# A change to a kernel

A Trainium2 kernel in Tile. Each change is traced through the code before it is run; then its result is given, and at the end why.

## The inputs

From the reference program:

~~~python
kernel_name = 'mk_recurrent_d1_jaxref_r4_1ce301'
~~~

The reference program's inputs, by name, type and shape:

~~~text
L0_attn_x: float32 [2, 2048, 256]
L0_attn_W_qkv: float32 [768, 256]
L0_attn_W_proj: float32 [256, 256]
L0_attn_b_proj: float32 [256]
L0_attn_ln_gamma: float32 [256]
L0_attn_ln_beta: float32 [256]
L0_attn_spatial_centers: float32 [256, 2]
L0_ffn_wqkv: float32 [2, 256, 1536]
L0_ffn_q_scale: float32 [2, 64]
L0_ffn_k_scale: float32 [2, 64]
L0_ffn_wo: float32 [2, 512, 256]
L0_ffn_ln_g: float32 [2, 256]
L0_ffn_ln_b: float32 [2, 256]
L0_ffn_w1: float32 [2, 256, 1364]
L0_ffn_b1: float32 [2, 1364]
L0_ffn_w2: float32 [2, 682, 256]
L0_ffn_b2: float32 [2, 256]
~~~

## The kernel

This version passes the check below.

~~~python
from contextlib import ExitStack
import numpy as np
import concourse.bass as bass
import concourse.tile as tile
from concourse import mybir
from concourse._compat import with_exitstack
from concourse.bass_isa import ReduceOp
from concourse.masks import make_identity
F32 = mybir.dt.float32
AF = mybir.ActivationFunctionType
ALU = mybir.AluOpType
AX = mybir.AxisListType
PSUM = bass.MemoryType.PSUM
B, N, D = 2, 2048, 256
P = 128
NT = N // P
CH = 512
NCH = N // CH
TPC = CH // P
EPS = 1e-5
NG, GH, HD, HP = 4, 4, 16, 32
NC_SP = 256
DEPTH, H2, HD2, INNER = 2, 8, 64, 512
HID = 682
NM = (HID + P - 1) // P
MASKED = -1e30
@with_exitstack
def gated_recurrent_kernel(ctx: ExitStack, tc: tile.TileContext, t: dict, out: bass.AP):
    nc = tc.nc
    xf = t["x"].rearrange("b n d -> (b n) d")
    x_ch = xf.rearrange("(c t p) d -> c p t d", t=TPC, p=P)
    out_ch = out.rearrange("b n d -> (b n) d").rearrange("(c t p) d -> c p t d", t=TPC, p=P)
    const = ctx.enter_context(tc.tile_pool(name="const", bufs=1))
    wpool = ctx.enter_context(tc.tile_pool(name="wpool", bufs=1))
    ident = const.tile([P, P], F32, name="ident")
    make_identity(nc, ident)
    eps_t = const.tile([P, 1], F32, name="eps_t")
    nc.gpsimd.memset(eps_t, EPS)
    mean_w = const.tile([P, P], F32, name="mean_w")
    nc.gpsimd.memset(mean_w, 1.0 / D)
    vecs = const.tile([P, DEPTH, 2 * NM + 6], F32, name="vecs")
    nc.scalar.dma_start(vecs, t["vecs"])
    b2_row = const.tile([P, D], F32, name="b2_row")
    nc.scalar.dma_start(b2_row, t["b2"][DEPTH - 1 : DEPTH, :].to_broadcast([P, D]))
    xA = [const.tile([P, 2, N + 1], F32, name=f"xA{b}") for b in range(B)]
    for b in range(B):
        nc.gpsimd.memset(xA[b][:, :, 0:1], 0.0)
    s_all = const.tile([P, B * NT, D], F32, name="s_all")
    with tc.tile_pool(name="ln", bufs=2) as lp, tc.tile_pool(name="ln1", bufs=1) as lp1, tc.tile_pool(
        name="ln_ps", bufs=4, space=PSUM
    ) as lps:
        gam = lp1.tile([P, D], F32, name="gam")
        nc.scalar.dma_start(gam, t["ln_gamma"][None, :].to_broadcast([P, D]))
        bet = lp1.tile([P, D], F32, name="bet")
        nc.scalar.dma_start(bet, t["ln_beta"][None, :].to_broadcast([P, D]))
        bpr = lp1.tile([P, D], F32, name="bpr")
        nc.scalar.dma_start(bpr, t["b_proj"][None, :].to_broadcast([P, D]))
        nc.vector.tensor_add(bet, bet, bpr)
        def stats(src, c, tag):
            mv = lp.tile([P, TPC, 2], F32, tag=f"mv{tag}", name=f"mv{tag}_{c}")
            for i in range(TPC):
                st = lp.tile([P, 6], F32, tag=f"st{tag}", name=f"st{tag}_{c}_{i}", bufs=4)
                nc.vector.bn_stats(st, src[:, i, :])
                nc.vector.bn_aggr(mv[:, i, :], st)
            rs = lp.tile([P, TPC], F32, tag=f"rs{tag}", name=f"rs{tag}_{c}")
            nc.scalar.activation(rs, mv[:, :, 1], AF.Sqrt, bias=eps_t)
            nc.vector.reciprocal(rs, rs)
            return mv, rs
        for c in range(B * NCH):
            b, cc = divmod(c, NCH)
            xt = lp.tile([P, TPC, D], F32, tag="xt", name=f"xt_{c}", bufs=3)
            nc.sync.dma_start(xt, x_ch[c])
            mv, rs = stats(xt, c, "a")
            xn = lp.tile([P, TPC, D], F32, tag="xn", name=f"xn_{c}")
            for i in range(TPC):
                nc.vector.tensor_scalar(
                    xn[:, i, :], xt[:, i, :], mv[:, i, 0:1], rs[:, i : i + 1], ALU.subtract, ALU.mult
                )
            for k in range(2):
                pt = lps.tile([P, CH], F32, tag="pt", name=f"pt_{c}_{k}")
                for i in range(TPC):
                    nc.tensor.transpose(pt[:, i * P : (i + 1) * P], xn[:, i, k * P : (k + 1) * P], ident)
                nc.scalar.copy(xA[b][:, k, 1 + cc * CH : 1 + (cc + 1) * CH], pt)
            mv, rs = stats(xn, c, "b")
            sl = s_all[:, c * TPC : (c + 1) * TPC, :]
            for i in range(TPC):
                nc.vector.tensor_scalar(
                    sl[:, i, :], xn[:, i, :], mv[:, i, 0:1], rs[:, i : i + 1], ALU.subtract, ALU.mult
                )
            nc.gpsimd.tensor_mul(sl, sl, gam[:, None, :].to_broadcast([P, TPC, D]))
            nc.gpsimd.tensor_add(sl, sl, bet[:, None, :].to_broadcast([P, TPC, D]))
    global_attention(tc, t, xA, s_all, ident)
    ffn_branch(tc, t, wpool, xA, s_all, ident, eps_t, mean_w, vecs, b2_row, x_ch, out_ch)
def spatial_bias(tc, t, pool):
    nc = tc.nc
    bias = pool.tile([P, 2, NC_SP], F32, name="bias")
    bias_last = pool.tile([1, NC_SP], F32, name="bias_last")
    with tc.tile_pool(name="sb", bufs=1) as sp:
        cb = sp.tile([P, NC_SP, 2], F32, name="cb")
        nc.sync.dma_start(
            cb.rearrange("p n c -> p (n c)"),
            t["centers"].rearrange("n c -> (n c)")[None, :].to_broadcast([P, 2 * NC_SP]),
        )
        cp = sp.tile([P, 3, 2], F32, name="cp")
        nc.gpsimd.memset(cp, 0.0)
        nc.sync.dma_start(cp[1:P, 0, :], t["centers"][0 : P - 1, :])
        nc.sync.dma_start(cp[:, 1, :], t["centers"][P - 1 : 2 * P - 1, :])
        nc.sync.dma_start(cp[0:1, 2, :], t["centers"][2 * P - 1 : 2 * P, :])
        dy = sp.tile([P, NC_SP], F32, name="dy")
        for kt in range(3):
            rows = P if kt < 2 else 1
            d = bias[:, kt, :] if kt < 2 else bias_last
            nc.vector.tensor_scalar(d, cb[:rows, :, 0], cp[:rows, kt, 0:1], None, ALU.subtract)
            nc.vector.tensor_mul(d, d, d)
            nc.vector.tensor_scalar(dy[:rows], cb[:rows, :, 1], cp[:rows, kt, 1:2], None, ALU.subtract)
            nc.vector.tensor_mul(dy[:rows], dy[:rows], dy[:rows])
            nc.vector.tensor_add(d, d, dy[:rows])
            nc.scalar.activation(d, d, AF.Sqrt)
        nc.vector.memset(bias[0:1, 0, :], 0.0)
        mx = sp.tile([P, 1], F32, name="mx")
        nc.vector.tensor_reduce(mx, bias.rearrange("p k n -> p (k n)"), AX.X, ALU.max)
        mx1 = sp.tile([1, 1], F32, name="mx1")
        nc.vector.tensor_reduce(mx1, bias_last, AX.X, ALU.max)
        nc.vector.tensor_max(mx[0:1], mx[0:1], mx1)
        mxa = sp.tile([P, 1], F32, name="mxa")
        nc.gpsimd.partition_all_reduce(mxa, mx, P, ReduceOp.max)
        on = sp.tile([P, 1], F32, name="on")
        nc.vector.tensor_scalar(on, mxa, 1e-6, -0.1, ALU.is_gt, ALU.mult)
        co = sp.tile([P, 1], F32, name="co")
        nc.vector.tensor_scalar_max(co, mxa, 1e-6)
        nc.vector.reciprocal(co, co)
        nc.vector.tensor_mul(co, co, on)
        nc.vector.tensor_scalar_mul(bias, bias, co)
        nc.vector.tensor_scalar_mul(bias_last, bias_last, co[0:1])
    return bias, bias_last
def global_attention(tc, t, xA, s_all, ident):
    nc = tc.nc
    with ExitStack() as ctx:
        cp = ctx.enter_context(tc.tile_pool(name="ga_c", bufs=1))
        bias, bias_last = spatial_bias(tc, t, cp)
        p2 = ctx.enter_context(tc.tile_pool(name="ga_2", bufs=2))
        ps_s = ctx.enter_context(tc.tile_pool(name="ps_s", bufs=2, space=PSUM))
        ps_m = ctx.enter_context(tc.tile_pool(name="ps_m", bufs=2, space=PSUM))
        ps_o = ctx.enter_context(tc.tile_pool(name="ps_o", bufs=1, space=PSUM))
        ps_x = ctx.enter_context(tc.tile_pool(name="ps_x", bufs=1, space=PSUM))
        w = {}
        for n in ("wq", "wk", "wv"):
            w[n] = cp.tile([P, 2, NG * P], F32, name=n)
            nc.scalar.dma_start(w[n], t[n])
        wp = cp.tile([P, NG, D], F32, name="wp")
        nc.scalar.dma_start(wp, t["wp"])
        ones = cp.tile([P, 2 * P + 1], F32, name="ones")
        nc.scalar.dma_start(ones, t["ones"])
        sel, ones_row, ones_col = ones[:, :P], ones[:, P : 2 * P], ones[:, 2 * P :]
        negm = [cp.tile([P, TPC * GH, HP], F32, name=f"negm{i}") for i in range(2)]
        for m in negm:
            nc.gpsimd.memset(m, 0.0)
        def prep(b, g):
            gs = slice(g * P, (g + 1) * P)
            qT = p2.tile([P, N], F32, tag="qT", name=f"qT_{b}_{g}")
            kT = p2.tile([P, N], F32, tag="kT", name=f"kT_{b}_{g}")
            v = p2.tile([P, NT, P], F32, tag="v", name=f"v_{b}_{g}")
            for c in range(NCH):
                cs = slice(c * CH, (c + 1) * CH)
                for n, dst in (("wq", qT), ("wk", kT)):
                    ps = ps_m.tile([P, CH], F32, tag="m", name=f"pp_{b}_{g}_{c}_{n}")
                    for k in range(2):
                        nc.tensor.matmul(
                            ps, w[n][:, k, gs], xA[b][:, k, 1 + c * CH : 1 + (c + 1) * CH],
                            start=(k == 0), stop=(k == 1),
                        )
                    if n == "wq":
                        nc.scalar.activation(dst[:, cs], ps, AF.Copy, scale=HD ** -0.5)
                    else:
                        nc.scalar.activation(dst[:, cs], ps, AF.Identity, bias=ones_col)
                ps = ps_m.tile([P, TPC, P], F32, tag="m", name=f"pv_{b}_{g}_{c}")
                for i in range(TPC):
                    at = 1 + c * CH + i * P
                    for k in range(2):
                        nc.tensor.matmul(
                            ps[:, i, :], xA[b][:, k, at : at + P], w["wv"][:, k, gs],
                            start=(k == 0), stop=(k == 1),
                        )
                nc.vector.tensor_add(
                    v[:, c * TPC : (c + 1) * TPC, :], ps, ones_row[:, None, :].to_broadcast([P, TPC, P])
                )
            return qT, kT, v
        def max_steps(u, qT, kT):
            b, g, qc = u
            name = f"{b}_{g}_{qc}"
            mx = p2.tile([P, TPC * GH, NCH], F32, tag="mx", name=f"mx_{name}")
            res = {}
            def group(i, c):
                for j in range(GH):
                    rows = slice(j * HP, (j + 1) * HP)
                    ps = ps_m.tile([P, CH], F32, tag="m", name=f"pm_{name}_{i}_{c}_{j}")
                    at = qc * CH + i * P
                    nc.tensor.matmul(
                        ps, qT[rows, at : at + P], kT[rows, c * CH : (c + 1) * CH], start=True, stop=True
                    )
                    nc.vector.tensor_reduce(mx[:, i * GH + j, c : c + 1], ps, AX.X, ALU.max)
            def last():
                nm = negm[(g * NCH + qc) % 2]
                nc.vector.tensor_reduce(nm[:, :, HD : HD + 1], mx, AX.X, ALU.max, negate=True)
                ps = ps_x.tile([P, CH], F32, tag="x", name=f"pn_{name}")
                for i in range(TPC):
                    nc.tensor.transpose(
                        ps[:, i * P : (i + 1) * P],
                        nm[:, i * GH : (i + 1) * GH, :].rearrange("p j d -> p (j d)"),
                        ident,
                    )
                qa = p2.tile([P, CH], F32, tag="qa", name=f"qa_{name}")
                nc.vector.tensor_add(qa, qT[:, qc * CH : (qc + 1) * CH], ps)
                res["qa"] = qa
            steps = [(lambda i=i, c=c: group(i, c)) for i in range(TPC) for c in range(NCH)]
            return steps, last, res
        def attend(u, qa, kT, v, others, last):
            b, g, qc = u
            name = f"{b}_{g}_{qc}"
            po = ps_o.tile([P, CH], F32, tag="o", name=f"po_{name}")
            def weighted(kt, pr):
                for j in range(GH):
                    nc.tensor.matmul(
                        po[j * HP : (j + 1) * HP, :], v[:, kt, j * HP : (j + 1) * HP], pr[j // 2][:, j % 2, :],
                        start=(kt == 0), stop=(kt == NT - 1),
                    )
            before = None
            for kt in range(NT):
                pr = []
                for h in range(2):
                    ps = ps_s.tile([P, 2, CH], F32, tag="s", name=f"ps_{name}_{kt}_{h}")
                    for jj in range(2):
                        rows = slice((2 * h + jj) * HP, (2 * h + jj + 1) * HP)
                        nc.tensor.matmul(
                            ps[:, jj, :], kT[rows, kt * P : (kt + 1) * P], qa[rows, :], start=True, stop=True
                        )
                    if qc == 0 and kt < 3:
                        bt = bias[:, kt, :] if kt < 2 else bias_last
                        n = bt.shape[0]
                        sl = ps[:n, :, 1 : 1 + NC_SP]
                        nc.vector.tensor_add(sl, sl, bt[:, None, :].to_broadcast([n, 2, NC_SP]))
                    e = p2.tile([P, 2, CH], F32, tag="e", name=f"e_{name}_{kt}_{h}", bufs=5)
                    nc.scalar.activation(e, ps, AF.Exp)
                    pr.append(e)
                if before is not None:
                    weighted(*before)
                before = (kt, pr)
                for _ in range(2 if kt < 4 else 1):
                    if others:
                        others.pop(0)()
                if not others and last is not None:
                    last()
                    last = None
            weighted(*before)
            o = p2.tile([P, CH], F32, tag="o", name=f"o_{name}")
            nc.scalar.copy(o, po)
            pd = ps_x.tile([P, CH], F32, tag="x", name=f"pd_{name}")
            nc.tensor.matmul(pd, sel, o, start=True, stop=True)
            rd = p2.tile([P, CH], F32, tag="rd", name=f"rd_{name}")
            nc.vector.reciprocal(rd, pd)
            nc.gpsimd.tensor_mul(o, o, rd)
            for i in range(0, TPC, 2):
                px = ps_x.tile([P, 2, D], F32, tag="x", name=f"px_{name}_{i}")
                for ii in range(2):
                    nc.tensor.matmul(
                        px[:, ii, :], o[:, (i + ii) * P : (i + ii + 1) * P], wp[:, g, :], start=True, stop=True
                    )
                at = b * NT + qc * TPC + i
                nc.vector.tensor_add(s_all[:, at : at + 2, :], s_all[:, at : at + 2, :], px)
        units = [(b, g, qc) for b in range(B) for g in range(NG) for qc in range(NCH)]
        qkv = prep(0, 0)
        steps, last, res = max_steps(units[0], qkv[0], qkv[1])
        for f in steps:
            f()
        last()
        for n, u in enumerate(units):
            qa, cur = res["qa"], qkv
            steps, last = [], None
            if n + 1 < len(units):
                nxt = units[n + 1]
                if nxt[2] == 0:
                    qkv = prep(nxt[0], nxt[1])
                steps, last, res = max_steps(nxt, qkv[0], qkv[1])
            attend(u, qa, cur[1], cur[2], steps, last)
def ffn_branch(tc, t, wpool, xA, s_all, ident, eps_t, mean_w, vecs, b2_row, x_ch, out_ch):
    nc = tc.nc
    with ExitStack() as ctx:
        cp = ctx.enter_context(tc.tile_pool(name="ff_c", bufs=1))
        ps_b = ctx.enter_context(tc.tile_pool(name="ps_b", bufs=3, space=PSUM))
        ps_1 = ctx.enter_context(tc.tile_pool(name="ps_1", bufs=2, space=PSUM))
        mask = cp.tile([P, 2 * P], F32, name="mask")
        nc.gpsimd.memset(mask, 0.0)
        nc.gpsimd.affine_select(
            out=mask[:, :P], in_=mask[:, :P], compare_op=ALU.is_ge, fill=MASKED, base=0,
            pattern=[[1, P]], channel_multiplier=-1,
        )
        nc.gpsimd.affine_select(
            out=mask[:, P:], in_=mask[:, P:], compare_op=ALU.is_ge, fill=MASKED, base=0,
            pattern=[[-1, P]], channel_multiplier=1,
        )
        def load_layer(l):
            W = {}
            W["qkv"] = wpool.tile([P, 2, 3 * INNER], F32, tag="wqkv", name=f"wqkv_{l}")
            for k in range(2):
                nc.sync.dma_start(W["qkv"][:, k, :], t["wqkv"][l, k * P : (k + 1) * P, :])
            W["tc"] = cp.tile([P, NT, 2, HD2], F32, tag="tcos", name=f"tcos_{l}")
            nc.sync.dma_start(W["tc"], t["rot"][:, 0])
            W["ts"] = cp.tile([P, NT, 2, HD2], F32, tag="tsin", name=f"tsin_{l}")
            nc.sync.dma_start(W["ts"], t["rot"][:, 1])
            sc = cp.tile([P, 2, 2, HD2], F32, tag="sc", name=f"sc_{l}")
            hf = HD2 // 2
            for i, n in enumerate(("q_scale", "k_scale")):
                row = t[n][l : l + 1, :]
                nc.sync.dma_start(sc[:, 0, i, :], row.to_broadcast([P, HD2]))
                nc.sync.dma_start(sc[:, 1, i, :hf], row[:, hf:].to_broadcast([P, hf]))
                nc.sync.dma_start(sc[:, 1, i, hf:], row[:, :hf].to_broadcast([P, hf]))
            for i, n in enumerate(("tc", "ts")):
                nc.gpsimd.tensor_mul(
                    W[n].rearrange("p t q d -> p t (q d)"), W[n].rearrange("p t q d -> p t (q d)"),
                    sc[:, i].rearrange("p q d -> p (q d)")[:, None, :].to_broadcast([P, NT, 2 * HD2]),
                )
            W["o"] = wpool.tile([P, INNER // P, D], F32, tag="wo", name=f"wo_{l}")
            nc.sync.dma_start(W["o"], t["wo"][l].rearrange("(c p) n -> p c n", p=P))
            W["1"] = wpool.tile([P, 2, 2 * HID], F32, tag="w1", name=f"w1_{l}")
            for k in range(2):
                nc.sync.dma_start(W["1"][:, k, :], t["w1"][l, k * P : (k + 1) * P, :])
            W["2"] = wpool.tile([P, NM, D], F32, tag="w2", name=f"w2_{l}")
            full = HID // P
            nc.sync.dma_start(
                W["2"][:, :full, :], t["w2"][l, : full * P, :].rearrange("(m p) n -> p m n", p=P)
            )
            nc.sync.dma_start(W["2"][: HID - full * P, full, :], t["w2"][l, full * P :, :])
            return W
        def residual(pool, b, cc, add):
            at = 1 + cc * CH
            held = None
            for k in range(2):
                whole = k == 0 or cc == NCH - 1
                n = CH if whole else CH - 1
                ps, col = add(k)
                x = xA[b][:, k, at : at + CH]
                if not whole:
                    held = pool.tile([P, 1], F32, tag="held", name=f"held_{b}_{cc}")
                    nc.vector.scalar_tensor_tensor(held, ps[:, n:], col, x[:, n:], ALU.add, ALU.add)
                nc.vector.scalar_tensor_tensor(x[:, :n], ps[:, :n], col, x[:, :n], ALU.add, ALU.add)
            return held
        def release(b, cc, held):
            if held is not None:
                nc.vector.tensor_copy(xA[b][:, 1, cc * CH : cc * CH + 1], held)
        def attention(l, b, W, pool):
            held = None
            kv = {}
            for cc in range(NCH):
                nm = f"{l}_{b}_{cc}"
                ss = pool.tile([P, TPC, 2 * H2], F32, tag="ss", name=f"ss_{nm}")
                rots = []
                for i in range(TPC):
                    ti = cc * TPC + i
                    pqk = ps_b.tile([P, 2, INNER], F32, tag="b", name=f"pqk_{nm}_{i}")
                    pv = ps_1.tile([P, INNER], F32, tag="1", name=f"pv_{nm}_{i}")
                    for n in range(3):
                        dst = pqk[:, n, :] if n < 2 else pv
                        for k in range(2):
                            at = ti * P + (1 if k == 0 else 0)
                            nc.tensor.matmul(
                                dst, xA[b][:, k, at : at + P], W["qkv"][:, k, n * INNER : (n + 1) * INNER],
                                start=(k == 0), stop=(k == 1),
                            )
                    v = pool.tile([P, INNER], F32, tag="v", name=f"v_{nm}_{i}", bufs=6)
                    nc.scalar.copy(v, pv)
                    tmp = pool.tile([P, 2 * INNER], F32, tag="tmp", name=f"sq_{nm}_{i}")
                    nc.scalar.activation(tmp, pqk.rearrange("p q d -> p (q d)"), AF.Square)
                    nc.vector.tensor_reduce(
                        ss[:, i, :], tmp.rearrange("p (h d) -> p h d", d=HD2), AX.X, ALU.add
                    )
                    rot = pool.tile([P, 2, H2, HD2], F32, tag="rot", name=f"rot_{nm}_{i}", bufs=5)
                    swp = pool.tile([P, 2, H2, HD2], F32, tag="tmp", name=f"swp_{nm}_{i}")
                    src = pqk.rearrange("p q (h d) -> p q h d", d=HD2)
                    hf = HD2 // 2
                    tcs, tsn = W["tc"][:, ti, :, None, :], W["ts"][:, ti, :, None, :]
                    nc.vector.tensor_mul(rot, src, tcs.to_broadcast([P, 2, H2, HD2]))
                    nc.vector.tensor_mul(
                        swp[..., :hf], src[..., hf:], tsn[..., :hf].to_broadcast([P, 2, H2, hf])
                    )
                    nc.vector.tensor_mul(
                        swp[..., hf:], src[..., :hf], tsn[..., hf:].to_broadcast([P, 2, H2, hf])
                    )
                    nc.gpsimd.tensor_add(rot, rot, swp)
                    rots.append(rot)
                    kv[ti] = [v, None]
                release(b, cc, held)
                rn = pool.tile([P, TPC, 2 * H2], F32, tag="rn", name=f"rn_{nm}")
                nc.vector.tensor_scalar_max(rn, ss, 1e-24)
                nc.scalar.activation(rn, rn, AF.Sqrt)
                nc.vector.reciprocal(rn, rn)
                oT = pool.tile([P, INNER // P, CH], F32, tag="oT", name=f"oT_{nm}", bufs=1)
                for i in range(TPC):
                    window(l, b, cc, i, rots[i], rn[:, i, :], kv, oT, pool)
                def add(k):
                    ps = ps_1.tile([P, CH], F32, tag="1", name=f"px_{nm}_{k}")
                    for c in range(INNER // P):
                        nc.tensor.matmul(
                            ps, W["o"][:, c, k * P : (k + 1) * P], oT[:, c, :],
                            start=(c == 0), stop=(c == INNER // P - 1),
                        )
                    return ps, 0.0
                held = residual(pool, b, cc, add)
        def window(l, b, cc, i, rot, rn, kv, oT, pool):
            nm = f"{l}_{b}_{cc}_{i}"
            wi = cc * TPC + i
            rv = rot.rearrange("p q h d -> p (q h) d")
            nc.gpsimd.tensor_mul(rv, rv, rn[:, :, None].to_broadcast([P, 2 * H2, HD2]))
            rf = rot.rearrange("p q h d -> p (q h d)")
            pt = ps_b.tile([P, 8, P], F32, tag="b", name=f"pt_{nm}")
            for c in range(8):
                nc.tensor.transpose(pt[:, c, :], rf[:, c * P : (c + 1) * P], ident)
            qT = pool.tile([P, 4, P], F32, tag="qT", name=f"qT_{nm}")
            nc.scalar.copy(qT, pt[:, :4, :])
            kT = pool.tile([P, 4, P], F32, tag="kT", name=f"kT_{nm}", bufs=3)
            nc.scalar.copy(kT, pt[:, 4:, :])
            kv[wi][1] = kT
            parts = (0, 1) if wi > 0 else (1,)
            lo = parts[0] * P
            keys = {1: kv[wi]}
            if wi > 0:
                keys[0] = kv[wi - 1]
            nw = 2 * P - lo
            mx = pool.tile([P, H2], F32, tag="wmx", name=f"wmx_{nm}")
            ls = pool.tile([P, H2], F32, tag="wls", name=f"wls_{nm}")
            pTs = []
            for hb in range(2):
                ps = ps_b.tile([P, 4, 2 * P], F32, tag="b", name=f"ps_{nm}_{hb}")
                for hh in range(4):
                    h = 4 * hb + hh
                    rows = slice((h % 2) * HD2, (h % 2 + 1) * HD2)
                    slot = (hh % 2) * 2 + hh // 2
                    for pa in parts:
                        nc.tensor.matmul(
                            ps[:, slot, pa * P : (pa + 1) * P], qT[rows, h // 2, :], keys[pa][1][rows, h // 2, :],
                            start=True, stop=True,
                        )
                sm = pool.tile([P, 4, 2 * P], F32, tag="sm", name=f"sm_{nm}_{hb}")
                nc.vector.tensor_add(
                    sm[:, :, lo:], ps[:, :, lo:], mask[:, None, lo:].to_broadcast([P, 4, nw])
                )
                nc.vector.tensor_reduce(mx[:, 4 * hb : 4 * hb + 4], sm[:, :, lo:], AX.X, ALU.max, negate=True)
                for slot in range(4):
                    at = 4 * hb + slot
                    nc.scalar.activation(
                        sm[:, slot, lo:], sm[:, slot, lo:], AF.Exp,
                        bias=mx[:, at : at + 1], accum_out=ls[:, at : at + 1],
                    )
                pp = ps_b.tile([P, 8, P], F32, tag="b", name=f"pp_{nm}_{hb}")
                for slot in range(4):
                    for pa in parts:
                        nc.tensor.transpose(pp[:, 2 * slot + pa, :], sm[:, slot, pa * P : (pa + 1) * P], ident)
                pT = pool.tile([P, 4, 2, P], F32, tag="pT", name=f"pT_{nm}_{hb}")
                p4 = pp.rearrange("p (s a) n -> p s a n", a=2)
                if hb == 0:
                    nc.vector.tensor_copy(pT[:, :, parts[0] :, :], p4[:, :, parts[0] :, :])
                else:
                    nc.scalar.copy(pT[:, :, parts[0] :, :], p4[:, :, parts[0] :, :])
                pTs.append(pT)
            nc.vector.reciprocal(ls, ls)
            po = ps_1.tile([P, H2, HD2], F32, tag="1", name=f"po_{nm}")
            for hb in range(2):
                for slot in range(4):
                    h = 4 * hb + (slot % 2) * 2 + slot // 2
                    for pa in parts:
                        nc.tensor.matmul(
                            po[:, 4 * hb + slot, :], pTs[hb][:, slot, pa, :],
                            keys[pa][0][:, h * HD2 : (h + 1) * HD2],
                            start=(pa == parts[0]), stop=(pa == parts[-1]),
                        )
            o = pool.tile([P, 2, 2, 2, HD2], F32, tag="o", name=f"o_{nm}")
            for hb in range(2):
                nc.vector.tensor_mul(
                    o[:, hb].rearrange("p a c d -> p c a d"),
                    po[:, 4 * hb : 4 * hb + 4, :].rearrange("p (c a) d -> p c a d", c=2),
                    ls[:, 4 * hb : 4 * hb + 4].rearrange("p (c a) -> p c a", c=2)[..., None].to_broadcast(
                        [P, 2, 2, HD2]
                    ),
                )
            of = o.rearrange("p x a c d -> p (x a c d)")
            pq = ps_1.tile([P, 4, P], F32, tag="1", name=f"pq_{nm}")
            for c in range(4):
                nc.tensor.transpose(pq[:, c, :], of[:, c * P : (c + 1) * P], ident)
            nc.scalar.copy(oT[:, :, i * P : (i + 1) * P], pq)
        def ffn(l, b, W, pool):
            final = l == DEPTH - 1
            held = None
            for cc in range(NCH):
                nm = f"f{l}_{b}_{cc}"
                if final:
                    xt = pool.tile([P, TPC, D], F32, tag="xt", name=f"x_{nm}")
                    nc.sync.dma_start(xt, x_ch[b * NCH + cc])
                hs = [xA[b][:, k, cc * CH + 1 - k : (cc + 1) * CH + 1 - k] for k in range(2)]
                pm = ps_1.tile([P, CH], F32, tag="1", name=f"pm_{nm}")
                for k in range(2):
                    nc.tensor.matmul(pm, mean_w, hs[k], start=(k == 0), stop=(k == 1))
                hc = pool.tile([P, 2, CH], F32, tag="hc", name=f"hc_{nm}")
                for k in range(2):
                    nc.vector.tensor_sub(hc[:, k, :], hs[k], pm)
                if not final:
                    release(b, cc, held)
                sq = pool.tile([P, 2, CH], F32, tag="sq", name=f"sq_{nm}")
                nc.scalar.activation(sq, hc, AF.Square)
                pw = ps_1.tile([P, CH], F32, tag="1", name=f"pw_{nm}")
                for k in range(2):
                    nc.tensor.matmul(pw, mean_w, sq[:, k, :], start=(k == 0), stop=(k == 1))
                rs = pool.tile([P, CH], F32, tag="rs", name=f"rs_{nm}")
                nc.scalar.activation(rs, pw, AF.Sqrt, bias=eps_t)
                nc.vector.reciprocal(rs, rs)
                V = vecs[:, l, :]
                for k in range(2):
                    c0 = 2 * NM + k
                    nc.vector.tensor_mul(hc[:, k, :], hc[:, k, :], rs)
                    nc.vector.tensor_scalar(
                        hc[:, k, :], hc[:, k, :], V[:, c0 : c0 + 1], V[:, c0 + 2 : c0 + 3], ALU.mult, ALU.add
                    )
                u = pool.tile([P, NM, CH], F32, tag="u", name=f"u_{nm}")
                for m in range(NM):
                    mw = min(P, HID - m * P)
                    pg = ps_b.tile([P, 2, CH], F32, tag="b", name=f"pg_{nm}_{m}")
                    for n in range(2):
                        at = n * HID + m * P
                        for k in range(2):
                            nc.tensor.matmul(
                                pg[:mw, n, :], W["1"][:, k, at : at + mw], hc[:, k, :],
                                start=(k == 0), stop=(k == 1),
                            )
                    gl = pool.tile([P, CH], F32, tag="gl", name=f"gl_{nm}_{m}")
                    nc.scalar.activation(gl[:mw], pg[:mw, 1, :], AF.Gelu, bias=V[:mw, NM + m : NM + m + 1])
                    nc.vector.scalar_tensor_tensor(
                        u[:mw, m, :], pg[:mw, 0, :], V[:mw, m : m + 1], gl[:mw], ALU.add, ALU.mult
                    )
                if not final:
                    def add(k):
                        ps = ps_1.tile([P, CH], F32, tag="1", name=f"py_{nm}_{k}")
                        for m in range(NM):
                            mw = min(P, HID - m * P)
                            nc.tensor.matmul(
                                ps, W["2"][:mw, m, k * P : (k + 1) * P], u[:mw, m, :],
                                start=(m == 0), stop=(m == NM - 1),
                            )
                        c0 = 2 * NM + 4 + k
                        return ps, V[:, c0 : c0 + 1]
                    held = residual(pool, b, cc, add)
                    continue
                y = pool.tile([P, TPC, D], F32, tag="y", name=f"y_{nm}")
                for i in range(TPC):
                    ts = slice(i * P, (i + 1) * P)
                    ps = ps_1.tile([P, D], F32, tag="1", name=f"pz_{nm}_{i}")
                    for m in range(NM):
                        mw = min(P, HID - m * P)
                        nc.tensor.matmul(
                            ps, u[:mw, m, ts], W["2"][:mw, m, :], start=(m == 0), stop=False
                        )
                    for k in range(2):
                        at = 1 + cc * CH + i * P
                        nc.tensor.matmul(
                            ps[:, k * P : (k + 1) * P], xA[b][:, k, at : at + P], ident,
                            start=False, stop=(k == 1),
                        )
                    nc.vector.tensor_add(y[:, i, :], ps, b2_row)
                nc.scalar.activation(y, y, AF.Silu)
                at = (b * NCH + cc) * TPC
                nc.gpsimd.tensor_mul(y, y, s_all[:, at : at + TPC, :])
                nc.gpsimd.tensor_add(y, y, xt)
                nc.sync.dma_start(out_ch[b * NCH + cc], y)
        for l in range(DEPTH):
            W = load_layer(l)
            with tc.tile_pool(name=f"at{l}", bufs=2) as pool:
                for b in range(B):
                    attention(l, b, W, pool)
            with tc.tile_pool(name=f"ff{l}", bufs=2) as pool:
                for b in range(B):
                    ffn(l, b, W, pool)
def _padded_heads(w):
    wt = np.zeros((D, NG * GH, HP), w.dtype)
    wt[:, :, :HD] = w.T.reshape(D, NG * GH, HD)
    return np.ascontiguousarray(wt.reshape(2, P, NG * P).transpose(1, 0, 2))
def _rotary_tables():
    f = np.float32
    half = np.arange(0, HD2, 2, dtype=f)
    inv = (f(1.0) / np.power(f(10000.0), half / f(HD2))).astype(f)
    pos = np.arange(N, dtype=f)
    fr = pos[:, None] * inv[None, :]
    cos, sin = np.cos(fr), np.sin(fr)
    base = (half + f(0.4 * HD2)) / f(1.4 * HD2)
    scale = np.power(base[None, :], ((pos - f(N // 2)) / f(64.0))[:, None]).astype(f)
    tab = np.empty((2, N, 2, HD2), f)
    for i, (c, s) in enumerate(((cos * scale * f(8.0), sin * scale * f(8.0)), (cos / scale, sin / scale))):
        tab[0, :, i] = np.concatenate([c, c], -1)
        tab[1, :, i] = np.concatenate([-s, s], -1)
    return np.ascontiguousarray(tab.reshape(2, NT, P, 2, HD2).transpose(2, 0, 1, 3, 4))
def _ones():
    one = np.zeros((P, 2 * P + 1), np.float32)
    rows = np.arange(P)
    mark = rows % HP == HD
    one[:, :P] = mark[:, None] & (rows[:, None] // HP == rows[None, :] // HP)
    one[:, P : 2 * P] = mark[None, :]
    one[:, 2 * P] = mark
    return one
def _layout(i):
    f = {k: np.ascontiguousarray(v) for k, v in i.items()}
    wqkv = f["L0_attn_W_qkv"]
    wp = np.zeros((NG * GH, HP, D), np.float32)
    wp[:, :HD] = f["L0_attn_W_proj"].T.reshape(NG * GH, HD, D)
    vecs = np.zeros((P, DEPTH, 2 * NM + 6), np.float32)
    for l in range(DEPTH):
        for n in range(2):
            col = np.zeros(NM * P, np.float32)
            col[:HID] = f["L0_ffn_b1"][l, n * HID : (n + 1) * HID]
            vecs[:, l, n * NM : (n + 1) * NM] = col.reshape(NM, P).T
        for n, name in enumerate(("L0_ffn_ln_g", "L0_ffn_ln_b", "L0_ffn_b2")):
            vecs[:, l, 2 * NM + 2 * n : 2 * NM + 2 * n + 2] = f[name][l].reshape(2, P).T
    return {
        "x": f["L0_attn_x"],
        "wq": _padded_heads(wqkv[:D]),
        "wk": _padded_heads(wqkv[D : 2 * D]),
        "wv": _padded_heads(wqkv[2 * D :]),
        "wp": np.ascontiguousarray(wp.reshape(NG, P, D).transpose(1, 0, 2)),
        "b_proj": f["L0_attn_b_proj"],
        "ln_gamma": f["L0_attn_ln_gamma"],
        "ln_beta": f["L0_attn_ln_beta"],
        "centers": f["L0_attn_spatial_centers"],
        "ones": _ones(),
        "rot": _rotary_tables(),
        "vecs": vecs,
        "wqkv": f["L0_ffn_wqkv"],
        "q_scale": f["L0_ffn_q_scale"],
        "k_scale": f["L0_ffn_k_scale"],
        "wo": f["L0_ffn_wo"],
        "w1": f["L0_ffn_w1"],
        "w2": f["L0_ffn_w2"],
        "b2": f["L0_ffn_b2"],
    }
def kernel(**inputs):
    import concourse.bacc as _bacc
    from concourse.bass_utils import run_bass_kernel_spmd as _run
    nc = _bacc.Bacc("TRN2", target_bir_lowering=False, num_devices=1)
    arrays, args = {}, {}
    for name, a in _layout(inputs).items():
        arrays[f"in_{name}_dram"] = a
        args[name] = nc.dram_tensor(
            f"in_{name}_dram", a.shape, mybir.dt.from_np(a.dtype), kind="ExternalInput"
        ).ap()
    out = nc.dram_tensor("out_0_dram", (B, N, D), F32, kind="ExternalOutput").ap()
    with tile.TileContext(nc) as tc:
        gated_recurrent_kernel(tc, args, out)
    r = _run(nc, [arrays], core_ids=[0])
    return r.results[0]["out_0_dram"]
~~~

## The check

Each version is built for the chip and then run in the instruction-level simulator with its race detector on. The run must end, and the outputs must be finite and agree with the reference within bounds. A version can fail by a data race, a semaphore race, a deadlock, NaN or inf, wrong values, a read of memory that it has not written, or a refusal by the build. The simulator fills memory that was never written with NaN and refuses most reads of bytes that still belong to an earlier tile. Tile gives a tile its slot at its first write; tiles of one tag take their slots in the order in which the code first writes them, while other ready work may be reordered; a deadlock over slots is found when the kernel is built.

## Change 1, to the kernel above

~~~diff
--- before.py
+++ after.py
@@ -31,7 +31,6 @@
     x_ch = xf.rearrange("(c t p) d -> c p t d", t=TPC, p=P)
     out_ch = out.rearrange("b n d -> (b n) d").rearrange("(c t p) d -> c p t d", t=TPC, p=P)
     const = ctx.enter_context(tc.tile_pool(name="const", bufs=1))
-    wpool = ctx.enter_context(tc.tile_pool(name="wpool", bufs=1))
     ident = const.tile([P, P], F32, name="ident")
     make_identity(nc, ident)
     eps_t = const.tile([P, 1], F32, name="eps_t")
@@ -90,7 +89,7 @@
             nc.gpsimd.tensor_mul(sl, sl, gam[:, None, :].to_broadcast([P, TPC, D]))
             nc.gpsimd.tensor_add(sl, sl, bet[:, None, :].to_broadcast([P, TPC, D]))
     global_attention(tc, t, xA, s_all, ident)
-    ffn_branch(tc, t, wpool, xA, s_all, ident, eps_t, mean_w, vecs, b2_row, x_ch, out_ch)
+    ffn_branch(tc, t, xA, s_all, ident, eps_t, mean_w, vecs, b2_row, x_ch, out_ch)
 def spatial_bias(tc, t, pool):
     nc = tc.nc
     bias = pool.tile([P, 2, NC_SP], F32, name="bias")
@@ -133,16 +132,16 @@
         nc.vector.tensor_scalar_mul(bias, bias, co)
         nc.vector.tensor_scalar_mul(bias_last, bias_last, co[0:1])
     return bias, bias_last
+PATTERN = "P1 P0 S2 S1 P3 S0 S1 S2 P3 S3 P2 P1 P0 V V X S0 P2 S3".split()
+LEAD = 4
+NB = 7
 def global_attention(tc, t, xA, s_all, ident):
     nc = tc.nc
     with ExitStack() as ctx:
         cp = ctx.enter_context(tc.tile_pool(name="ga_c", bufs=1))
         bias, bias_last = spatial_bias(tc, t, cp)
         p2 = ctx.enter_context(tc.tile_pool(name="ga_2", bufs=2))
-        ps_s = ctx.enter_context(tc.tile_pool(name="ps_s", bufs=2, space=PSUM))
-        ps_m = ctx.enter_context(tc.tile_pool(name="ps_m", bufs=2, space=PSUM))
-        ps_o = ctx.enter_context(tc.tile_pool(name="ps_o", bufs=1, space=PSUM))
-        ps_x = ctx.enter_context(tc.tile_pool(name="ps_x", bufs=1, space=PSUM))
+        psr = ctx.enter_context(tc.tile_pool(name="ps_r", bufs=1, space=PSUM))
         w = {}
         for n in ("wq", "wk", "wv"):
             w[n] = cp.tile([P, 2, NG * P], F32, name=n)
@@ -151,141 +150,201 @@
         nc.scalar.dma_start(wp, t["wp"])
         ones = cp.tile([P, 2 * P + 1], F32, name="ones")
         nc.scalar.dma_start(ones, t["ones"])
-        sel, ones_row, ones_col = ones[:, :P], ones[:, P : 2 * P], ones[:, 2 * P :]
+        ones_row, ones_col = ones[:, P : 2 * P], ones[:, 2 * P :]
         negm = [cp.tile([P, TPC * GH, HP], F32, name=f"negm{i}") for i in range(2)]
         for m in negm:
             nc.gpsimd.memset(m, 0.0)
-        def prep(b, g):
-            gs = slice(g * P, (g + 1) * P)
-            qT = p2.tile([P, N], F32, tag="qT", name=f"qT_{b}_{g}")
-            kT = p2.tile([P, N], F32, tag="kT", name=f"kT_{b}_{g}")
-            v = p2.tile([P, NT, P], F32, tag="v", name=f"v_{b}_{g}")
-            for c in range(NCH):
-                cs = slice(c * CH, (c + 1) * CH)
-                for n, dst in (("wq", qT), ("wk", kT)):
-                    ps = ps_m.tile([P, CH], F32, tag="m", name=f"pp_{b}_{g}_{c}_{n}")
-                    for k in range(2):
-                        nc.tensor.matmul(
-                            ps, w[n][:, k, gs], xA[b][:, k, 1 + c * CH : 1 + (c + 1) * CH],
-                            start=(k == 0), stop=(k == 1),
-                        )
-                    if n == "wq":
-                        nc.scalar.activation(dst[:, cs], ps, AF.Copy, scale=HD ** -0.5)
-                    else:
-                        nc.scalar.activation(dst[:, cs], ps, AF.Identity, bias=ones_col)
-                ps = ps_m.tile([P, TPC, P], F32, tag="m", name=f"pv_{b}_{g}_{c}")
-                for i in range(TPC):
-                    at = 1 + c * CH + i * P
-                    for k in range(2):
-                        nc.tensor.matmul(
-                            ps[:, i, :], xA[b][:, k, at : at + P], w["wv"][:, k, gs],
-                            start=(k == 0), stop=(k == 1),
-                        )
-                nc.vector.tensor_add(
-                    v[:, c * TPC : (c + 1) * TPC, :], ps, ones_row[:, None, :].to_broadcast([P, TPC, P])
-                )
-            return qT, kT, v
-        def max_steps(u, qT, kT):
-            b, g, qc = u
-            name = f"{b}_{g}_{qc}"
-            mx = p2.tile([P, TPC * GH, NCH], F32, tag="mx", name=f"mx_{name}")
-            res = {}
-            def group(i, c):
-                for j in range(GH):
-                    rows = slice(j * HP, (j + 1) * HP)
-                    ps = ps_m.tile([P, CH], F32, tag="m", name=f"pm_{name}_{i}_{c}_{j}")
-                    at = qc * CH + i * P
+        ctx.enter_context(tc.manual_schedule())
+        units = [(b, g, qc) for b in range(B) for g in range(NG) for qc in range(NCH)]
+        groups = [(b, g) for b in range(B) for g in range(NG)]
+        turn = [0]
+        def bank(name, shape=(P, CH)):
+            turn[0] += 1
+            return psr.tile(list(shape), F32, tag=f"r{turn[0] % NB}", name=name)
+        qkv = {}
+        def open_group(gi):
+            b, g = groups[gi]
+            qkv[gi] = (
+                p2.tile([P, N], F32, tag="qT", name=f"qT_{b}_{g}"),
+                p2.tile([P, N], F32, tag="kT", name=f"kT_{b}_{g}"),
+                p2.tile([P, NT, P], F32, tag="v", name=f"v_{b}_{g}"),
+            )
+        def prep_qk(gi, n, c):
+            b, g = groups[gi]
+            dst = qkv[gi][0 if n == "wq" else 1][:, c * CH : (c + 1) * CH]
+            ps = bank(f"pp_{b}_{g}_{c}_{n}")
+            for k in range(2):
+                nc.tensor.matmul(
+                    ps, w[n][:, k, g * P : (g + 1) * P], xA[b][:, k, 1 + c * CH : 1 + (c + 1) * CH],
+                    start=(k == 0), stop=(k == 1),
+                )
+            if n == "wq":
+                nc.scalar.activation(dst, ps, AF.Copy, scale=HD ** -0.5)
+            else:
+                nc.scalar.activation(dst, ps, AF.Identity, bias=ones_col)
+        def prep_v(gi, c):
+            b, g = groups[gi]
+            ps = bank(f"pv_{b}_{g}_{c}", (P, TPC, P))
+            for i in range(TPC):
+                at = 1 + c * CH + i * P
+                for k in range(2):
                     nc.tensor.matmul(
-                        ps, qT[rows, at : at + P], kT[rows, c * CH : (c + 1) * CH], start=True, stop=True
+                        ps[:, i, :], xA[b][:, k, at : at + P], w["wv"][:, k, g * P : (g + 1) * P],
+                        start=(k == 0), stop=(k == 1),
                     )
-                    nc.vector.tensor_reduce(mx[:, i * GH + j, c : c + 1], ps, AX.X, ALU.max)
-            def last():
-                nm = negm[(g * NCH + qc) % 2]
-                nc.vector.tensor_reduce(nm[:, :, HD : HD + 1], mx, AX.X, ALU.max, negate=True)
-                ps = ps_x.tile([P, CH], F32, tag="x", name=f"pn_{name}")
-                for i in range(TPC):
-                    nc.tensor.transpose(
-                        ps[:, i * P : (i + 1) * P],
-                        nm[:, i * GH : (i + 1) * GH, :].rearrange("p j d -> p (j d)"),
-                        ident,
-                    )
-                qa = p2.tile([P, CH], F32, tag="qa", name=f"qa_{name}")
-                nc.vector.tensor_add(qa, qT[:, qc * CH : (qc + 1) * CH], ps)
-                res["qa"] = qa
-            steps = [(lambda i=i, c=c: group(i, c)) for i in range(TPC) for c in range(NCH)]
-            return steps, last, res
-        def attend(u, qa, kT, v, others, last):
-            b, g, qc = u
-            name = f"{b}_{g}_{qc}"
-            po = ps_o.tile([P, CH], F32, tag="o", name=f"po_{name}")
-            def weighted(kt, pr):
-                for j in range(GH):
-                    nc.tensor.matmul(
-                        po[j * HP : (j + 1) * HP, :], v[:, kt, j * HP : (j + 1) * HP], pr[j // 2][:, j % 2, :],
-                        start=(kt == 0), stop=(kt == NT - 1),
-                    )
-            before = None
-            for kt in range(NT):
-                pr = []
-                for h in range(2):
-                    ps = ps_s.tile([P, 2, CH], F32, tag="s", name=f"ps_{name}_{kt}_{h}")
-                    for jj in range(2):
-                        rows = slice((2 * h + jj) * HP, (2 * h + jj + 1) * HP)
-                        nc.tensor.matmul(
-                            ps[:, jj, :], kT[rows, kt * P : (kt + 1) * P], qa[rows, :], start=True, stop=True
-                        )
-                    if qc == 0 and kt < 3:
-                        bt = bias[:, kt, :] if kt < 2 else bias_last
-                        n = bt.shape[0]
-                        sl = ps[:n, :, 1 : 1 + NC_SP]
-                        nc.vector.tensor_add(sl, sl, bt[:, None, :].to_broadcast([n, 2, NC_SP]))
-                    e = p2.tile([P, 2, CH], F32, tag="e", name=f"e_{name}_{kt}_{h}", bufs=5)
-                    nc.scalar.activation(e, ps, AF.Exp)
-                    pr.append(e)
-                if before is not None:
-                    weighted(*before)
-                before = (kt, pr)
-                for _ in range(2 if kt < 4 else 1):
-                    if others:
-                        others.pop(0)()
-                if not others and last is not None:
-                    last()
-                    last = None
-            weighted(*before)
-            o = p2.tile([P, CH], F32, tag="o", name=f"o_{name}")
-            nc.scalar.copy(o, po)
-            pd = ps_x.tile([P, CH], F32, tag="x", name=f"pd_{name}")
-            nc.tensor.matmul(pd, sel, o, start=True, stop=True)
-            rd = p2.tile([P, CH], F32, tag="rd", name=f"rd_{name}")
-            nc.vector.reciprocal(rd, pd)
-            nc.gpsimd.tensor_mul(o, o, rd)
-            for i in range(0, TPC, 2):
-                px = ps_x.tile([P, 2, D], F32, tag="x", name=f"px_{name}_{i}")
-                for ii in range(2):
-                    nc.tensor.matmul(
-                        px[:, ii, :], o[:, (i + ii) * P : (i + ii + 1) * P], wp[:, g, :], start=True, stop=True
-                    )
-                at = b * NT + qc * TPC + i
-                nc.vector.tensor_add(s_all[:, at : at + 2, :], s_all[:, at : at + 2, :], px)
-        units = [(b, g, qc) for b in range(B) for g in range(NG) for qc in range(NCH)]
-        qkv = prep(0, 0)
-        steps, last, res = max_steps(units[0], qkv[0], qkv[1])
-        for f in steps:
+            nc.vector.tensor_add(
+                qkv[gi][2][:, c * TPC : (c + 1) * TPC, :], ps, ones_row[:, None, :].to_broadcast([P, TPC, P])
+            )
+        def prep_pieces(gi):
+            return (
+                [lambda: open_group(gi)]
+                + [(lambda c=c: prep_qk(gi, "wk", c)) for c in range(NCH)]
+                + [(lambda c=c: prep_qk(gi, "wq", c)) for c in range(NCH)]
+                + [(lambda c=c: prep_v(gi, c)) for c in range(NCH)]
+            )
+        mxs, qas = {}, {}
+        taken = [0] * GH
+        def max_piece(j):
+            n, at = divmod(taken[j], TPC * NCH)
+            if n >= len(units):
+                return
+            taken[j] += 1
+            i, c = divmod(at, NCH)
+            b, g, qc = units[n]
+            qT, kT, _ = qkv[b * NG + g]
+            if n not in mxs:
+                mxs[n] = p2.tile([P, TPC * GH, NCH], F32, tag="mx", name=f"mx_{n}")
+            rows = slice(j * HP, (j + 1) * HP)
+            ps = bank(f"pm_{n}_{i}_{c}_{j}")
+            q0 = qc * CH + i * P
+            nc.tensor.matmul(
+                ps, qT[rows, q0 : q0 + P], kT[rows, c * CH : (c + 1) * CH], start=True, stop=True
+            )
+            nc.vector.tensor_reduce(mxs[n][:, i * GH + j, c : c + 1], ps, AX.X, ALU.max)
+            if all(x >= (n + 1) * TPC * NCH for x in taken):
+                nc.vector.tensor_reduce(negm[n % 2][:, :, HD : HD + 1], mxs[n], AX.X, ALU.max, negate=True)
+                others.insert(0, lambda: augment(n))
+        def augment(n):
+            b, g, qc = units[n]
+            nm = negm[n % 2]
+            ps = bank(f"pn_{n}")
+            for i in range(TPC):
+                nc.tensor.transpose(
+                    ps[:, i * P : (i + 1) * P],
+                    nm[:, i * GH : (i + 1) * GH, :].rearrange("p j d -> p (j d)"),
+                    ident,
+                )
+            qas[n] = p2.tile([P, CH], F32, tag="qa", name=f"qa_{n}")
+            nc.vector.tensor_add(qas[n], qkv[b * NG + g][0][:, qc * CH : (qc + 1) * CH], ps)
+        es = {}
+        scored = [0] * GH
+        summed = [0]
+        pos = {}
+        def score_piece(j):
+            n, kt = divmod(scored[j], NT)
+            if n >= len(units):
+                return
+            scored[j] += 1
+            b, g, qc = units[n]
+            kT = qkv[b * NG + g][1]
+            rows = slice(j * HP, (j + 1) * HP)
+            ps = bank(f"ps_{n}_{kt}_{j}")
+            nc.tensor.matmul(ps, kT[rows, kt * P : (kt + 1) * P], qas[n][rows, :], start=True, stop=True)
+            if qc == 0 and kt < 3:
+                bt = bias[:, kt, :] if kt < 2 else bias_last
+                m = bt.shape[0]
+                nc.vector.tensor_add(ps[:m, 1 : 1 + NC_SP], ps[:m, 1 : 1 + NC_SP], bt)
+            e = p2.tile([P, CH], F32, tag="e", name=f"e_{n}_{kt}_{j}", bufs=18)
+            nc.scalar.activation(e, ps, AF.Exp)
+            es[n, kt, j] = e
+        def sum_piece():
+            n, kt = divmod(summed[0] - 2, NT)
+            summed[0] += 1
+            if n < 0 or n >= len(units):
+                return
+            b, g, qc = units[n]
+            v = qkv[b * NG + g][2]
+            if kt == 0:
+                pos[n] = psr.tile([P, CH], F32, tag="o", name=f"po_{n}")
+            for j in range(GH):
+                nc.tensor.matmul(
+                    pos[n][j * HP : (j + 1) * HP, :], v[:, kt, j * HP : (j + 1) * HP], es.pop((n, kt, j)),
+                    start=(kt == 0), stop=(kt == NT - 1),
+                )
+            if kt == NT - 1:
+                o = p2.tile([P, CH], F32, tag="o", name=f"o_{n}")
+                after.append(lambda: nc.scalar.copy(o, pos.pop(n)))
+                others[:0] = [lambda: sums(n, o)]
+        def sums(n, o):
+            ps = bank(f"pd_{n}", (P, TPC, P))
+            for i in range(TPC):
+                nc.tensor.transpose(ps[:, i, :], o[:, i * P : (i + 1) * P], ident)
+            rd = p2.tile([P, TPC, GH, 1], F32, tag="rd", name=f"rd_{n}")
+            nc.vector.reciprocal(
+                rd, ps.rearrange("p i (j d) -> p i j d", d=HP)[:, :, :, HD : HD + 1]
+            )
+            rb = p2.tile([P, TPC, GH, HP], F32, tag="rb", name=f"rb_{n}", bufs=1)
+            nc.gpsimd.tensor_copy(rb, rd.to_broadcast([P, TPC, GH, HP]))
+            others.insert(0, lambda: normalize(n, o, rb))
+        def normalize(n, o, rb):
+            ps = bank(f"pr_{n}")
+            for i in range(TPC):
+                nc.tensor.transpose(
+                    ps[:, i * P : (i + 1) * P], rb[:, i].rearrange("p j d -> p (j d)"), ident
+                )
+            nc.vector.tensor_mul(o, o, ps)
+            others[:0] = [lambda: project(n, o, 0), lambda: project(n, o, 2)]
+        def project(n, o, i):
+            b, g, qc = units[n]
+            ps = bank(f"px_{n}_{i}", (P, 2, D))
+            for ii in range(2):
+                nc.tensor.matmul(
+                    ps[:, ii, :], o[:, (i + ii) * P : (i + ii + 1) * P], wp[:, g, :], start=True, stop=True
+                )
+            at = b * NT + qc * TPC + i
+            nc.vector.tensor_add(s_all[:, at : at + 2, :], s_all[:, at : at + 2, :], ps)
+        others, after = [], []
+        for f in prep_pieces(0):
             f()
-        last()
-        for n, u in enumerate(units):
-            qa, cur = res["qa"], qkv
-            steps, last = [], None
-            if n + 1 < len(units):
-                nxt = units[n + 1]
-                if nxt[2] == 0:
-                    qkv = prep(nxt[0], nxt[1])
-                steps, last, res = max_steps(nxt, qkv[0], qkv[1])
-            attend(u, qa, cur[1], cur[2], steps, last)
-def ffn_branch(tc, t, wpool, xA, s_all, ident, eps_t, mean_w, vecs, b2_row, x_ch, out_ch):
+        for _ in range(TPC * NCH + LEAD):
+            for j in range(GH):
+                max_piece(j)
+        while others:
+            others.pop(0)()
+        periods = len(units) * NT // 2 + 1
+        prep_from = {}
+        for n, (b, g, qc) in enumerate(units):
+            gi = b * NG + g
+            if qc == 0 and gi + 1 < len(groups):
+                prep_from[n * NT // 2 + 5] = gi + 1
+        prep = []
+        for t2 in range(periods + 4):
+            if t2 in prep_from:
+                prep = prep_pieces(prep_from[t2])
+                prep.pop(0)()
+            for f in after:
+                f()
+            after.clear()
+            for op in PATTERN:
+                if op[0] == "P":
+                    max_piece(int(op[1]))
+                elif op[0] == "S":
+                    score_piece(int(op[1]))
+                elif op == "V":
+                    sum_piece()
+                elif others:
+                    others.pop(0)()
+                elif prep:
+                    prep.pop(0)()
+        for f in after:
+            f()
+        while others:
+            others.pop(0)()
+def ffn_branch(tc, t, xA, s_all, ident, eps_t, mean_w, vecs, b2_row, x_ch, out_ch):
     nc = tc.nc
     with ExitStack() as ctx:
         cp = ctx.enter_context(tc.tile_pool(name="ff_c", bufs=1))
+        wpool = ctx.enter_context(tc.tile_pool(name="wpool", bufs=1))
         ps_b = ctx.enter_context(tc.tile_pool(name="ps_b", bufs=3, space=PSUM))
         ps_1 = ctx.enter_context(tc.tile_pool(name="ps_1", bufs=2, space=PSUM))
         mask = cp.tile([P, 2 * P], F32, name="mask")
~~~

### Trace

1. The diff, hunk by hunk.
 - `wpool` leaves the outer kernel and is opened inside `ffn_branch`; the signature and the call lose the argument.
 - `PATTERN`, `LEAD = 4` and `NB = 7` are new.
 - The four PSUM pools become `psr` with `bufs=1`: tags `r0`..`r6` through `bank()`, plus tag `o`.
 - `sel` goes; `tc.manual_schedule()` is entered.
 - `prep`, `max_steps` and `attend` become pieces: `prep_qk`, `prep_v`, `max_piece`, `augment`, `score_piece`, `sum_piece`, `sums`, `normalize`, `project`.
 - SBUF tags: `e` becomes [P, CH] with 18 bufs; `o`, `rd` and `rb` carry the normalisation.
 - The driver runs `PATTERN` once per period, with the lists `others`, `after` and `prep`.

2. Does PSUM fit? `r0`..`r6` are seven tags of one slot each, and `o` is the eighth. Each tile is 512 fp32 = 2 KiB, one bank. `ps_x` and the rest are gone, so 8 of 8 banks are used.

3. `wpool`: is any user left outside `ffn_branch`? `load_layer` alone names it, and it is a closure in that function, after the pool opens. The new signature agrees with the call.

4. What does a period do? Each of P0..P3 and S0..S3 occurs twice, V twice and X once, 19 entries. So each period advances `taken[j]` by 2, `scored[j]` by 2 and `summed` by 2. A unit is 16 steps, or 8 periods.

5. Does `qas[n]` exist before its scores? The lead-in runs `max_piece` 20 rounds. At round 16, j=3 completes unit 0 and queues `augment(0)`; `while others` runs it before the loop. Unit 1 needs `taken` = 32, reached from 20 + 2·6 at the end of t2=5, with the last `P2`. X at t2=6 runs `augment(1)`; scores of unit 1 start at t2=8. Two periods of slack.

6. Are the projections of a group ready? Group 1 is opened at t2=5. X is free for `prep` at t2 = 5, 7, 12, 13, 15, 20, 21, giving four `wk` pieces and three `wq`. Unit 4's maxima begin when `taken` = 64, which is t2=22, and need all of `wk` and `wq` c=0. The `wq` c=3 piece comes at 23. `prep_v` comes at about 28, 29, 31 and 36; unit 4's kt=12 is summed at t2=39. Enough. Group 2 is opened at t2=37, after group 0's last sum at t2=32, so two slots of `qT`/`kT`/`v` suffice.

7. Does `e` with 18 slots stall? Eight tiles are made per period and read by V in the next. Before the two V's, the period has issued S2 S1 S0 S1 S2 S3, six more; 8 + 6 = 14 live. Below 18.

8. Now `sum_piece`: `n, kt = divmod(summed[0] - 2, NT)`.
 - t2=0: values -2 and -1 give n=-1 and return.
 - t2=1: kt=0 and 1, whose `es` were made at t2=0.
 - t2=8: `summed` = 16 gives kt=14, then 17 gives kt=15. So the second V of a period always ends a unit.

9. What does that end do? `o = p2.tile(...)` only names a tile. `after.append(lambda: nc.scalar.copy(o, pos.pop(n)))` puts off its only write. `others[:0] = [lambda: sums(n, o)]` puts its first reader at the very front. `after` is run only at `for f in after: f()`, at the top of the next period, t2=9.

10. Can the reader be popped before t2=9? The pattern's stretch is `P1 P0 V V X S0 P2 S3`. X stands directly behind the second V. At t2=8 that X finds `others` non-empty and pops index 0, which is `sums(0, o)`. It emits `nc.tensor.transpose(ps[:, i, :], o[:, i * P : (i + 1) * P], ident)` four times. At that point no instruction has written `o`. Does another piece take the X instead? Nothing lies between, and the insertion is at the front, so no.

11. Could dependency tracking repair the order? Tile records dependencies from the accesses in code order. Here the read comes first in the code and the copy after it, so at best the copy waits on the transposes. Nothing makes the transposes wait for a later writer. Tile also gives a slot at the first write, and this tile has had none; in tag `o` of `ga_2` no tile precedes it, so the bytes under it hold no earlier unit's `o` for unit 0.

12. Consequences if it ran on: the sums row would be taken from unwritten bytes, `rd` would be their reciprocal, and `rb` would spread it. `normalize(0, ...)` at t2=9 follows the copy and would multiply the good `o` by a bad factor. Unit 1 repeats this at t2=16, and later units would meet a slot holding an earlier unit's `o`. NaN in the output is thus a downstream effect; the read itself comes first.

13. Remaining places, briefly.
 - `pos`: unit 1's first matmul is at t2=9 in V, after the copy at the top of that period, so the single `o` bank follows in order.
 - `negm[n % 2]`: the reduce for unit n+2 is eight periods or more past `augment(n)`. It is ordered.
 - `rb` goes through `nc.gpsimd.tensor_copy` from SBUF `rd` to SBUF; GpSimd touches no PSUM here. The Trainium skill's PSUM page forbids GpSimd there, and this respects it.
 - `nc.vector.tensor_mul(o, o, ps)` has a single PSUM input.
 - The tail: unit 31 ends at `summed` = 513, t2=256; the loop goes to 260.

14. Weighing. One fault was found, and it is on the issue path of every unit: `V V X` runs `sums` before the deferred copy into `o`. It does not depend on timing. The expected first failure is the refusal of, or complaint over, a read of a tile never written, at the transposes of unit 0. NaN, or a stop by the builder over a tile with no slot, is a less likely label for the same event.

Verdict before the run: it reads memory that it has not written, or goes out of bounds (chance of passing: 4 in 100).

### Result

The version produced NaN or inf.

~~~text
NonfiniteError: pd_0_1540 has 2048 nan elements, 100%
~~~

## Trying a fix

Step 10 found it. `pd_0` in `pd_0_1540` is the bank of `sums(0, o)`; 2048 is the 128·4·4 elements that `nc.vector.reciprocal` reads of it, all NaN because `o` was unwritten. The repair queues `sums` behind the deferred copy.

~~~diff
--- before.py
+++ after.py
@@ -275,5 +275,5 @@
                 o = p2.tile([P, CH], F32, tag="o", name=f"o_{n}")
                 after.append(lambda: nc.scalar.copy(o, pos.pop(n)))
-                others[:0] = [lambda: sums(n, o)]
+                after.append(lambda: others.insert(0, lambda: sums(n, o)))
         def sums(n, o):
             ps = bank(f"pd_{n}", (P, TPC, P))
~~~

`after` now runs the copy and then queues `sums`, so the X of t2=9 reads a written `o`. Normalisation and projections move to t2=10 to 12, clear of `augment` at 14. Group 1 still has seven prep pieces by t2=21, and its last `prep_v` comes at 32, before 39. Unit 31 drains by t2=260. The remaining risk is a wrong value or race that the NaN hid. Chance of passing: 90 in 100.

The patched version passed the check.

The pass bears out the cause, though it does not show which instruction raised the message; the patched version was not run on a chip. The patch cures the fault: `sums` enters `others` only after the copy. It gives up the earlier X, so `sums`, `normalize` and both `project` calls come one period later. Another place is `sum_piece`: emit the copy there, giving up its deferral; that was not run.

## Why change 1 failed

Dependencies follow the order in which the code emits the accesses: a read emitted first cannot wait for a later write. The check adds that memory never written holds NaN. Before the change, `nc.scalar.copy(o, po)` stood ahead of the `pd` matmul in `attend`. On a chip the same order would give wrong values: the transposes would take leftover bytes, and `normalize` would scale good sums by factors made from them.

The trace in hindsight. Steps 9 to 11 decided it: copy deferred, reader put first, X directly behind the second V.

Step 9 is wrong in "its only write": the copy is the first write of `o`, and `nc.vector.tensor_mul(o, o, ps)` in `normalize` writes it again. That later write does not help the transposes.

Step 14 is false in "The expected first failure is the refusal of, or complaint over, a read of a tile never written, at the transposes of unit 0": the run reported NaN in `pd_0`, the transposes' result. Its "less likely label" for NaN falls with it, and so does the class named in the verdict, although the unwritten read is the cause. Step 12's "NaN in the output is thus a downstream effect" was not reached: NaN was found in `pd_0`, before any output.

Step 8 is false as written in "So the second V of a period always ends a unit": the second V ends a unit only where `kt` is 15, once in eight periods. What holds is that a unit ends only at a second V.

Step 12's "later units would meet a slot holding an earlier unit's `o`" was not run.

To carry over. When a change defers a tile's write into one work list and queues its reader in another, run the drain order by hand at the trip where both are filled, and check that the write is emitted before the first pop that can reach the reader.
